# A change to a kernel

A Trainium2 kernel in raw Bass. Each change is traced through the code before it is run; then its result is given, and at the end why.

## The inputs

From the reference program:

~~~python
kernel_name = 'mk_decoder_preln_d1_seqx_r4_d9ed11'
~~~

The reference program's inputs, by name, type and shape:

~~~text
x: float32 [64, 128, 256]
ctx_1024: float32 [64, 128, 256]
L0_attn_qkv_w: float32 [256, 768]
L0_attn_qkv_b: float32 [768]
L0_attn_rq_w: float32 [256, 64]
L0_attn_rq_b: float32 [64]
L0_attn_rkv_w: float32 [256, 128]
L0_attn_rkv_b: float32 [128]
L0_attn_rout_w: float32 [64, 256]
L0_attn_rout_b: float32 [256]
L0_attn_out_w: float32 [256, 256]
L0_attn_out_b: float32 [256]
L0_attn_gl_w: float32 [16, 1]
L0_attn_gr_w: float32 [16, 1]
L0_xattn_Wq: float32 [256, 256]
L0_xattn_bq: float32 [256]
L0_xattn_Wk: float32 [256, 256]
L0_xattn_bk: float32 [256]
L0_xattn_Wv: float32 [256, 256]
L0_xattn_bv: float32 [256]
L0_xattn_gamma: float32 [256]
L0_xattn_beta: float32 [256]
L0_ffn_slot_init: float32 [64, 256]
L0_ffn_slot_scale: float32 [64, 1]
L0_ffn_w1: float32 [128, 512]
L0_ffn_b1: float32 [128]
L0_ffn_w2: float32 [64, 128]
L0_ffn_b2: float32 [64]
L0_ffn_gru_wih: float32 [768, 256]
L0_ffn_gru_whh: float32 [768, 256]
L0_ffn_gru_bih: float32 [768]
L0_ffn_gru_bhh: float32 [768]
L0_ffn_wv: float32 [256, 256]
L0_ffn_bv: float32 [256]
L0_ffn_wo: float32 [256, 256]
L0_ffn_bo: float32 [256]
L0_ffn_tau: float32 [1]
~~~

## The kernel

This version passes the check below. Parts that the changes do not touch are left out, as marked.

~~~python
from contextlib import ExitStack
import concourse.bass as bass
from concourse import mybir
F32 = mybir.dt.float32
BF16 = mybir.dt.bfloat16
ALU = mybir.AluOpType
ACT = mybir.ActivationFunctionType
AX = mybir.AxisListType
B, S, D = 64, 128, 256
C = D // 128
H, HD = 16, 16
LH, LAT = 4, S // 2
# ... lines 13 to 17 left out
SLOTS, TOPK = 64, 8
# ... lines 19 to 54 left out
def decoder(nc, a, out):
    with ExitStack() as ctx:
# ... lines 57 to 60 left out
        score_banks = ctx.enter_context(nc.psum_tensor("score_banks", [128, 4, 512], F32))
        bank = [score_banks[:, b, :] for b in range(4)]
# ... lines 63 to 66 left out
        ident_bf = sb("ident_bf", [128, 128], BF16)
        with ExitStack() as kept:
            cross = CrossWeights(nc, kept)
            with ExitStack() as scope:
                local_attention(nc, scope, sem, a, score_banks, side_banks, x_sb, ident, ident_bf, cross)
            slot_weights = SlotWeights(nc, kept, sem, a)
            with ExitStack() as scope:
                cross_attention(nc, scope, sem, a, score_banks, bank, x_sb, ident, ident_bf, cross, slot_weights)
            with ExitStack() as scope:
                slots(nc, scope, sem, a, out, bank, x_sb, ident, slot_weights)
class SlotWeights:
    def __init__(self, nc, scope, sem, a):
# ... lines 79 to 99 left out
        self.rows = [(self.b2, a["ffn_b2"]), (self.tau, a["ffn_tau"]), (self.b_ih, a["ffn_b_ih"]),
                     (self.b_hh, a["ffn_b_hh"]), (self.b_o, a["ffn_bo"])]
        self.slot = [(self.slot_init, a["ffn_slot_init"]), (self.slot_scale, a["ffn_slot_scale"])]
        self.all_loaded = 16 * (len(self.loads) + len(self.rows) + 2 * len(self.slot))
    def load(self, sp):
        for tile, src in self.loads:
            sp.dma_start(tile[:], src).then_inc(self.loaded, 16)
        for tile, src in self.rows:
            sp.dma_start(tile[:], src.partition_broadcast(128)).then_inc(self.loaded, 16)
        for k in range(2):
            half = slice(SLOTS * k, SLOTS * k + SLOTS)
            for tile, src in self.slot:
                sp.dma_start(tile[half, :], src).then_inc(self.loaded, 16)
class CrossWeights:
    def __init__(self, nc, scope):
# ... lines 115 to 122 left out
        self.mask = sb("mask_b", [128, 128], BF16)
# ... lines 124 to 129 left out
def local_attention(nc, scope, sem, a, score_banks, side_banks, x_sb, ident, ident_bf, cross):
# ... lines 131 to 136 left out
    HALF = LH * HD
# ... lines 138 to 155 left out
    mask = sb("mask", [128, 128], BF16)
# ... lines 157 to 177 left out
    sums = sb("sums", [128, 2, H])
# ... lines 179 to 235 left out
    with nc.Block() as block:
        @block.sync
        def _(sp):
# ... lines 239 to 263 left out
            sp.dma_start(w_rout[HD:HD + 1, 0:D], a["attn_rout_b"].unsqueeze(0)).then_inc(out_loaded, 16)
# ... lines 265 to 270 left out
            load_rows(cross.b_qk, a["xattn_qk_b"], cross_loaded)
            sp.dma_start(cross.w_v[:], a["xattn_v_w"]).then_inc(cross_loaded, 16)
            for tile, src in ((cross.b_v, a["xattn_v_b"]), (cross.gamma, a["xattn_gamma"]), (cross.beta, a["xattn_beta"])):
# ... lines 274 to 281 left out
        def _(pe):
# ... lines 283 to 290 left out
            def project(dst, e, first):
                for c in range(C):
                    mm = pe.matmul(dst[:, e * PT:e * PT + PT], w_qk[:, c, first + e, :], xn_t[:, c, :],
                                   start=(c == 0), stop=(c == C - 1), skip_group_check=True)
                return mm
            def project_k(at, e):
                if e == 0:
                    pe.wait_ge(xnT_ready, at.count(1, 1))
                    wait(pe, remote_ready, at.count(1, -1))
                    wait(pe, ls_step, at.count(3, -2))
                    if at.off == 0:
                        pe.wait_ge(weights_made, 1)
                project(k_bank, e, 2).then_inc(k_filled, 1)
            def project_q(at, e):
                project(q_bank, e, 0).then_inc(q_filled, 1)
            def project_lat(at):
# ... lines 307 to 310 left out
                for c in range(C):
                    for tt in range(2):
                        half = slice(HALF * tt, HALF * tt + HALF)
                        pe.matmul(lat_bank[half, 256:384], w_lat[:, c, 0:HALF], xn_t[:, c, S * tt:S * tt + S],
                                  start=(c == 0), stop=(c == C - 1), skip_group_check=True)
                for c in range(C):
                    for tt in range(2):
                        half = slice(HALF * tt, HALF * tt + HALF)
                        pe.matmul(lat_bank[half, 384:448], w_lat[:, c, HALF:], pooled[:, c, LAT * tt:LAT * tt + LAT],
                                  start=(c == 0), stop=(c == C - 1), skip_group_check=True)
                for c in range(C):
                    mm = pe.matmul(lat_bank[:, 448:512], pooled[:, c, :], w_v[:, c, VW:],
                                   start=(c == 0), stop=(c == C - 1), skip_group_check=True)
                mm.then_inc(lat_filled, 1)
            def project_v(at, tt):
                if tt == 0:
                    pe.wait_ge(k_ready, at.count(1, 1))
                    if at.off == 0:
                        pe.wait_ge(weights_made, 4)
                        pe.wait_ge(gates_step, 4)
                else:
                    pe.wait_ge(q_ready, at.count(1, 1))
                for c in range(C):
                    mm = pe.matmul(v_bank[tt][:, 0:VW], xn_t[:, c, S * tt:S * tt + S], w_v[:, c, 0:VW],
                                   start=(c == 0), stop=(c == C - 1), skip_group_check=True)
                mm.then_inc(v_filled, 1)
            def lat_scores(at):
# ... lines 338 to 342 left out
                for tt in range(2):
                    half = slice(HALF * tt, HALF * tt + HALF)
                    mm = pe.matmul(two_banks[:, tt, 0:LH * LAT], rq_f[half, :],
                                   rk_z[half, :, :].rearrange("p h l -> p (h l)"),
                                   start=True, stop=True, skip_group_check=True)
# ... lines 348 to 355 left out
            def lat_values(at):
                pe.wait_ge(lT_ready, at.count(1, 1))
                pe.wait_ge(rv_ready, at.count(1, 1))
                pe.wait_ge(maxT_ready, at.count(2, 2))
                pe.sem_inc(pe_turn, 1)
                for tt in range(2):
                    half = slice(LAT * tt, LAT * tt + LAT)
                    for h in range(LH):
                        mm = pe.matmul(lo_bank[tt][HW * h:HW * h + HW, 0:128], rv_heads[at.par][half, h, :],
                                       lat_t[half, h, :], start=True, stop=True, skip_group_check=True)
                mm.then_inc(lo_filled, 1)
            def remote_out(at):
                pe.wait_ge(lo_ready, at.count(2, 2))
                pe.wait_ge(ls_step, at.count(3, 4) if more(at) else at.count(3, 3))
                if at.off == 0:
                    pe.wait_ge(gates_step, 6)
                for tt in range(2):
                    mm = pe.matmul(two_banks[:, tt, 0:DG], lat_out[:, tt, :], w_rout[:],
                                   start=True, stop=True, skip_group_check=True)
                mm.then_inc(remote_filled, 1)
            def group(i):
                return slice(32 * i, 32 * i + 32)
            def half(i):
                return slice(64 * i, 64 * i + 64)
            def near_far(rows, i):
                return score_banks[rows, i, 0:384].rearrange("p (s k) -> p s k", s=2)
            def slot(i, j):
                return score_banks[:, i, 128 * j:128 * j + 128]
            def scores(at, tt):
                if tt == 0:
                    pe.wait_ge(q_ready, at.count(1, 1))
                    pe.wait_ge(k_ready, at.count(1, 1))
                    if at.off == 0:
                        pe.wait_ge(masks_made, 10)
                        pe.wait_ge(zeroed, 11)
                else:
                    pe.wait_ge(max_done, at.count(2, 1))
                    pe.sem_inc(pe_turn, 1)
                if tt == 0:
                    wait(pe, exp_done, at.count(2, 0))
                    pe.sem_inc(pe_turn, 1)
                for i in range(4):
                    for e in range(2):
                        rows = half((i + e) % 2)
                        pe.matmul(near_far(half(e), i)[:, :, 64:192], ident_bf[rows, rows],
                                  mask[rows, :].unsqueeze(1).to_broadcast([64, 2, 128]),
                                  start=True, stop=False, skip_group_check=True)
                for late in range(2):
                    for e in range(2):
                        for i in range(4):
                            mm = pe.matmul(near_far(half(e), i)[:, :, 128 * (1 - late):128 * (1 - late) + 64 * (1 + late)],
                                           q_f[at.par][group(i), e, S * tt + 64 * late:S * tt + 64 * late + 64],
                                           k_z[at.par][group(i), e, :, S * tt:S * tt + 64 * (1 + late)],
                                           start=False, stop=True, skip_group_check=True)
                mm.then_inc(sc_filled, 1)
            def max_transpose(at, tt):
                pe.wait_ge(max_step, at.count(4, 2 * tt + 2))
                if tt == 0:
                    wait(pe, av_ready, at.count(2, 0))
                elif more(at):
                    pe.wait_ge(rq_ready, at.count(1, 2))
                    pe.wait_ge(rk_ready, at.count(1, 2))
                    pe.wait_ge(rv_ready, at.count(1, 2))
                else:
                    pe.wait_ge(maxT_ready, at.count(2, 1))
                pe.transpose(maxT_bank[:].bitcast(BF16)[:, 0:128], max_part[:, tt, :], ident_bf[:]).then_inc(maxT_filled, 1)
            def scores_t(at, tt):
                if tt == 0:
                    pe.wait_ge(max_done, at.count(2, 2))
                else:
                    pe.wait_ge(exp_done, at.count(2, 1))
                toks = slice(S * tt, S * tt + S)
                for j in range(4):
                    for i in range(4):
                        pe.matmul(slot(i, j), k_z[at.par][group(i), j // 2, j % 2, toks],
                                  q_f[at.par][group(i), j // 2, toks], start=(j == 0), stop=False, skip_group_check=True)
                pe.wait_ge(maxT_ready, at.count(2, tt + 1))
                for j in range(4):
                    for i in range(4):
                        by_row = score_banks[:, i, :].rearrange("p (e j r) -> p j e r", e=2, j=4)
                        mm = pe.matmul(by_row[:, j], cross.slot_rows[group(i), j, :],
                                       max_t[group(i), tt, :].rearrange("p (e r) -> p e r", e=2),
                                       start=False, stop=True, skip_group_check=True)
                mm.then_inc(sct_filled, 1)
            def values(at, tt):
# ... lines 441 to 445 left out
                for h in range(H):
# ... lines 447 to 450 left out
                    mm = pe.matmul(av_bank[HW * j:HW * j + HW, 128 * g:128 * g + 128], v_heads[at.par][:, tt, h, :],
                                   probs_t[tt][:, 4 * g + slot_j, :], start=True, stop=True, skip_group_check=True)
# ... lines 453 to 460 left out
                    mm = pe.transpose(back_bank[:, 128 * g:128 * g + 128], av_t[tt][:, g, :], ident[:])
                mm.then_inc(back_filled, 1)
            def mix_transpose(at):
                pe.wait_ge(mixed, at.count(1, 1))
                pe.wait_ge(lo_ready, at.count(2, 4) if more(at) else at.count(2, 2))
                for tt in range(2):
                    for c in range(C):
                        mm = pe.transpose(mixT_bank[:, D * tt + 128 * c:D * tt + 128 * c + 128],
                                          mixed_x[:, tt, 128 * c:128 * c + 128], ident[:])
                mm.then_inc(mixT_filled, 1)
            def project_out(at):
                pe.wait_ge(mixT_ready, at.count(1, 1))
                for tt in range(2):
                    for c in range(C):
                        mm = pe.matmul(out_bank[:, D * tt:D * tt + D], mix_t[:, tt, c, :], w_out[:, c, :],
                                       start=(c == 0), stop=(c == C - 1), skip_group_check=True)
                mm.then_inc(out_filled, 1)
            def step(at):
                prev, old, following = at.back(), at.back(2), at.back(-1)
                if prev.real:
                    scores(prev, 0)
                if old.real:
                    back(old, 0)
                    values(old, 1)
                    remote_out(old)
                if prev.real:
                    scores(prev, 1)
                    max_transpose(prev, 0)
                if at.real:
                    project_k(at, 0)
                    project_k(at, 1)
                if old.real:
                    back(old, 1)
                if at.real:
                    project_q(at, 0)
                if prev.real:
                    scores_t(prev, 0)
                if at.real:
                    project_lat(at)
                    project_q(at, 1)
                if prev.real:
                    lat_transpose(prev)
                    max_transpose(prev, 1)
                if at.real:
                    project_v(at, 0)
                if prev.real:
                    scores_t(prev, 1)
                if prev.real:
                    lat_values(prev)
                if at.real:
                    project_v(at, 1)
                if following.real:
                    transpose_x(following)
                if prev.real:
                    values(prev, 0)
                if old.real:
                    mix_transpose(old)
                if at.real:
                    lat_scores(at)
                if old.real:
                    project_out(old)
            pe.wait_ge(ident_made, 2)
            transpose_x(At(0, 0))
            pairs(pe, step, TAIL, ahead=1)
        @block.scalar
        def _(act):
            def copy_xn(at):
                act.wait_ge(xnT_filled, at.count(1, 1))
                wait(act, v_filled, at.count(2, 0))
                nc.scalar.activation(xn_t[:].rearrange("p c t -> p (c t)"), xT_bank[:],
                                     ACT.Copy).then_inc(xnT_ready, 1)
            def evac_k(at):
# ... lines 533 to 536 left out
                for half in range(2):
                    for e in range(2):
                        ins = nc.scalar.activation(k_z[at.par][:, e, half, :], k_bank[:, e * PT:e * PT + PT], ACT.Identity,
                                                   bias=b_k[:, half, e:e + 1],
                                                   scale=cross.row_half[:, half:half + 1])
# ... lines 542 to 554 left out
            def copy_lat_t(at):
                act.wait_ge(lT_filled, at.count(1, 1))
                wait(act, lo_filled, at.count(1, 0))
                nc.scalar.activation(lat_t[:].rearrange("p h t -> p (h t)"), latT_bank[:], ACT.Copy).then_inc(lT_ready, 1)
# ... lines 559 to 564 left out
            def copy_remote(at):
                act.wait_ge(remote_filled, at.count(1, 1))
                wait(act, mixed, at.count(1, 0))
                nc.scalar.activation(remote[:], two_banks[:, :, 0:DG], ACT.Copy).then_inc(remote_ready, 1)
# ... lines 569 to 578 left out
                                     scale=SCALE).then_inc(exp_done, 1)
            def evac_av(at, tt):
                act.wait_ge(av_filled, at.count(2, tt + 1))
                wait(act, back_filled, at.count(2, tt - 1))
                nc.scalar.activation(av_t[tt][:].rearrange("p g t -> p (g t)"), av_bank[:],
                                     ACT.Copy).then_inc(av_ready, 1)
            def gate_tanh(at):
                act.wait_ge(z_ready, at.count(1, 1))
                wait(act, gate_ready, at.count(1, 0))
                nc.scalar.activation(gate_t[:], gate_z[:], ACT.Tanh, scale=0.5).then_inc(tanh_ready, 1)
            def copy_mix(at):
                act.wait_ge(mixT_filled, at.count(1, 1))
                wait(act, out_filled, at.count(1, 0))
                nc.scalar.activation(mix_t[:].rearrange("p t c n -> p (t c n)"), mixT_bank[:],
                                     ACT.Copy).then_inc(mixT_ready, 1)
            def by_group(w):
                return w[:].rearrange("p c g (hh d) -> p (c g) hh d", d=HD)
            def by_dim(w):
                return w[:].rearrange("p c g (d hh) -> p (c g) hh d", d=HD)
            def step(at):
                prev, old, following = at.back(), at.back(2), at.back(-1)
                if prev.real:
                    exp_lat(prev)
                if old.real:
                    evac_av(old, 1)
                    copy_remote(old)
                if prev.real:
                    copy_max(prev, 0)
                if at.real:
                    evac_k(at)
                if prev.real:
                    exp(prev, 0)
                if old.real:
                    gate_tanh(old)
                if prev.real:
                    copy_max(prev, 1)
                if at.real:
                    evac_q(at)
                if prev.real:
                    copy_lat_t(prev)
                if prev.real:
                    copy_lat_out(prev)
                    exp(prev, 1)
                if following.real:
                    copy_xn(following)
                if prev.real:
                    evac_av(prev, 0)
                if old.real:
                    copy_mix(old)
            act.wait_ge(qk_loaded, QK_LOADED)
            nc.scalar.activation(by_group(w_qk), by_dim(raw_qk), ACT.Copy).then_inc(weights_made, 1)
            copy_xn(At(0, 0))
            act.wait_ge(lat_loaded, LAT_LOADED)
            nc.scalar.activation(w_lat[:, :, HALF:], w_lat[:, :, HALF:], ACT.Copy, scale=0.5).then_inc(weights_made, 1)
            act.wait_ge(v_loaded, V_LOADED)
            nc.scalar.activation(w_v[:, :, VW:], raw_v[:, :, D:], ACT.Copy, scale=0.5).then_inc(weights_made, 1)
            nc.scalar.activation(w_v[:, :, 0:VW].rearrange("p c (h n) -> p c h n", n=HD + 1)[:, :, :, 0:HD],
                                 raw_v[:, :, 0:D].rearrange("p c (h n) -> p c h n", n=HD), ACT.Copy).then_inc(weights_made, 1)
            pairs(act, step, TAIL, ahead=1)
            act.wait_ge(cross_loaded, CROSS_LOADED)
            nc.scalar.activation(by_group(cross.w_qk), by_dim(raw_cross), ACT.Copy).then_inc(cross_made, 1)
            act.wait_ge(cross_made, 2)
        @block.vector
        def _(dve):
# ... lines 643 to 667 left out
            def evac_lat(at):
# ... lines 669 to 671 left out
                nc.vector.scalar_tensor_tensor(rk_z[:], lat_bank[:, 384:448].unsqueeze(1).to_broadcast([128, LH, LAT]),
                                               b_lat[:, 1:2], head_rows[:].unsqueeze(2).to_broadcast([128, LH, LAT]),
# ... lines 674 to 682 left out
            def lat_center(at):
                dve.wait_ge(ls_filled, at.count(1, 1))
                nc.vector.tensor_tensor(lat_masked[:].rearrange("p h t l -> p t h l"),
                                        two_banks[:, :, 0:LH * LAT].rearrange("p t (h l) -> p t h l", l=LAT),
                                        mask_lat[:].unsqueeze(1).to_broadcast([128, 2, LH, LAT]), ALU.add).then_inc(ls_step, 1)
# ... lines 688 to 692 left out
                nc.vector.tensor_tensor(lat_s[:].rearrange("p h t l -> p (h t) l"),
                                        lat_masked[:].rearrange("p h t l -> p (h t) l"),
                                        lat_max[:].rearrange("p h t -> p (h t)").unsqueeze(2)
                                        .to_broadcast([128, 2 * LH, LAT]), ALU.subtract).then_inc(ls_step, 1)
            def lat_norm(at):
# ... lines 698 to 704 left out
                nc.vector.scalar_tensor_tensor(lat_w[:].rearrange("p h t l -> p (h t) l"),
                                               lat_p[:].rearrange("p h t l -> p (h t) l"), lat_rows[:, 0:1],
                                               lat_inv[:].rearrange("p h t -> p (h t)").unsqueeze(2)
                                               .to_broadcast([128, 2 * LH, LAT]),
# ... lines 709 to 724 left out
            def normalise(at, tt):
# ... lines 726 to 733 left out
                nc.vector.tensor_tensor(heads(attn[:, tt, :], HD), src[:, :, 0:HD],
                                        inv[:, tt, :].unsqueeze(2).to_broadcast([128, H, HD]),
# ... lines 736 to 750 left out
            def gate_columns():
# ... lines 752 to 755 left out
                by_l = gate_l[:].unsqueeze(1).unsqueeze(1)
                nc.vector.tensor_tensor(products[:, 0:2], raw_v[:, :, 0:D].rearrange("p c (h n) -> p c h n", n=HD),
                                        by_l.to_broadcast([128, 2, H, HD]), ALU.mult)
                nc.vector.tensor_tensor(products[:, 2:3], raw_bv[:, 0:D].rearrange("p (h n) -> p h n", n=HD).unsqueeze(1),
                                        by_l.to_broadcast([128, 1, H, HD]), ALU.mult).then_inc(made_terms, 1)
# ... lines 761 to 766 left out
            def remote_columns():
                dve.wait_ge(out_loaded, OUT_LOADED)
                nc.vector.tensor_tensor(heads(gate_terms[:, 3, :], HD), heads(w_rout[:, 0:D], HD),
                                        gate_r[:].unsqueeze(1).to_broadcast([128, H, HD]), ALU.mult).then_inc(gates_step, 1)
                dve.wait_ge(gates_step, 5)
                nc.vector.tensor_reduce(w_rout[:, D:], heads(gate_terms[:, 3, :], HD), AX.X, ALU.add).then_inc(gates_step, 1)
            def step(at):
                prev, old = at.back(), at.back(2)
                following, second = at.back(-1), at.back(-2)
# ... lines 776 to 789 left out
                if following.real:
                    x_scale(following)
# ... lines 792 to 802 left out
                if following.real:
                    pool_tokens(following)
# ... lines 805 to 817 left out
            nc.vector.tensor_reduce(cross.row_half[:], ident[:].rearrange("p (i s d) -> p s i d", s=2, d=HD), AX.XY,
# ... lines 819 to 821 left out
            nc.vector.tensor_reduce(cross.row_slot[:], ident[:].rearrange("p (i r j) -> p j i r", i=4, j=4)[:, :, :, 0:2],
# ... lines 823 to 828 left out
            nc.vector.tensor_copy(cross.slot_rows[:], cross.row_slot[:].unsqueeze(2).to_broadcast([128, 4, 128])).then_inc(zeroed, 1)
            dve.wait_ge(qk_loaded, QK_LOADED)
            nc.vector.tensor_tensor(b_k[:], b_qk[:, 2:4].unsqueeze(1).to_broadcast([128, 2, 2]),
                                    cross.row_half[:].unsqueeze(2).to_broadcast([128, 2, 2]), ALU.mult).then_inc(bias_made, 1)
# ... lines 833 to 846 left out
            nc.vector.tensor_tensor(cross.b_k[:], cross.b_qk[:, 2:4].unsqueeze(1).to_broadcast([128, 2, 2]),
                                    cross.row_half[:].unsqueeze(2).to_broadcast([128, 2, 2]), ALU.mult).then_inc(cross_made, 1)
            dve.wait_ge(cross_made, 2)
        @block.gpsimd
        def _(pool):
            def x_pair(at):
                return x_sb[:, bass.ds(at.row, 2), :]
            def x_deviation(at):
                pool.wait_ge(ln_step, at.count(2, 2))
                nc.gpsimd.tensor_tensor(var_eps[:], moments[:, :, 1], cross.eps[:], ALU.add).then_inc(ln_eps, 1)
                pool.wait_ge(ln_eps, at.count(1, 1))
                nc.gpsimd.tensor_tensor(rstd[:], var_eps[:], cross.minus_half[:], ALU.pow).then_inc(ln_scaled, 1)
# ... lines 859 to 865 left out
            def bias_x(at):
# ... lines 867 to 869 left out
                nc.gpsimd.tensor_tensor(x_bias[:], x_pair(at), b_out[:].unsqueeze(1).to_broadcast([128, 2, D]),
# ... lines 871 to 876 left out
            def mix(at):
                pool.wait_ge(mix_step, at.count(2, 1))
                pool.wait_ge(gate_ready, at.count(1, 1))
                nc.gpsimd.tensor_tensor(gated[:].rearrange("p t (h n) -> p (t h) n", n=HD),
                                        less[:].rearrange("p t (h n) -> p (t h) n", n=HD),
                                        gate[:].rearrange("p t h -> p (t h)").unsqueeze(2)
                                        .to_broadcast([128, 2 * H, HD]), ALU.mult).then_inc(mix_step, 1)
# ... lines 884 to 899 left out
            nc.gpsimd.memset(cross.minus_half[:], -0.5)
            nc.gpsimd.memset(ones_sq[:], 1.0).then_inc(masks_made, 1)
            nc.gpsimd.memset(cross.eps[:], LN_EPS).then_inc(masks_made, 1)
            nc.gpsimd.memset(mask[:], 0.0).then_inc(masks_made, 1)
# ... lines 904 to 908 left out
            nc.gpsimd.tensor_copy(ident_bf[:], ident[:]).then_inc(ident_made, 1)
# ... lines 910 to 913 left out
            for r in range(2):
                pool.wait_ge(masks_made, 5 + r)
                rows = mask[64 * r:64 * r + 64]
                nc.gpsimd.affine_select(out=rows, in_=rows, pattern=[[0, 2], [-1, 64]], compare_op=ALU.is_ge,
                                        fill=NEG, base=-1, channel_multiplier=1).then_inc(masks_made, 1)
            pool.wait_ge(masks_made, 7)
            for r in range(2):
                nc.gpsimd.memset(mask[64 * r:64 * r + 1, 64:65], 0.0).then_inc(masks_made, 1)
# ... lines 922 to 924 left out
            nc.gpsimd.memset(cross.mask[:], 0.0).then_inc(cross_masked, 1)
            for r in range(2):
                pool.wait_ge(cross_masked, 1 + r)
                rows = cross.mask[64 * r:64 * r + 64]
                nc.gpsimd.affine_select(out=rows, in_=rows, pattern=[[0, 2], [-1, 64]], compare_op=ALU.is_ge,
# ... lines 930 to 932 left out
def cross_attention(nc, scope, sem, a, score_banks, bank, x_sb, ident, ident_bf, cross, slot_weights):
# ... lines 934 to 959 left out
    sums = sb("sums", [128, 2, H])
# ... lines 961 to 988 left out
    with nc.Block() as block:
# ... lines 990 to 1004 left out
        def _(pe):
# ... lines 1006 to 1013 left out
            def transpose_ctx(at):
                pe.wait_ge(ctx_loaded[at.par], at.turn(16, 16))
                wait(pe, v_ready, at.count(1, 0))
                for tt in range(2):
                    for c in range(C):
                        mm = pe.transpose(ctxT_bank[:, c * PT + tt * S:c * PT + tt * S + S],
                                          ctx_in[at.par][:, tt, 128 * c:128 * c + 128], ident[:])
                mm.then_inc(ctxT_filled, 1)
            def project(dst, e, first, src):
                for c in range(C):
                    mm = pe.matmul(dst[:, e * PT:e * PT + PT], cross.w_qk[:, c, first + e, :], src[:, c, :],
                                   start=(c == 0), stop=(c == C - 1), skip_group_check=True)
                return mm
            def project_k(at, e):
                if e == 0:
                    pe.wait_ge(ctxT_ready, at.count(1, 1))
                project(k_bank, e, 2, ctx_t).then_inc(k_filled, 1)
# ... lines 1031 to 1034 left out
            def project_v(at, tt):
                if tt == 0:
                    pe.wait_ge(k_ready, at.count(1, 1))
                for c in range(C):
                    mm = pe.matmul(v_bank[:, D * tt:D * tt + D], ctx_t[:, c, S * tt:S * tt + S], cross.w_v[:, c, :],
                                   start=(c == 0), stop=(c == C - 1), skip_group_check=True)
                mm.then_inc(v_filled, 1)
            def transpose_q(at):
                pe.wait_ge(q_ready, at.count(1, 1))
                wait(pe, attn_ready, at.count(2, -2))
                for tt in range(2):
                    for e in range(2):
                        mm = pe.transpose(qT_bank[:, D * tt + 128 * e:D * tt + 128 * e + 128],
                                          q_f[at.par][:, e, S * tt:S * tt + S], ident[:])
                mm.then_inc(qT_filled, 1)
            def group(i):
                return slice(32 * i, 32 * i + 32)
            def half(i):
                return slice(64 * i, 64 * i + 64)
            def near_far(rows, i):
                return score_banks[rows, i, 0:384].rearrange("p (s k) -> p s k", s=2)
            def slot(i, j):
                return score_banks[:, i, 128 * j:128 * j + 128]
            def scores(at, tt):
                if tt == 0:
                    pe.wait_ge(q_ready, at.count(1, 1))
                    pe.wait_ge(k_ready, at.count(1, 1))
                else:
                    pe.wait_ge(max_done, at.count(2, 1))
                    pe.sem_inc(pe_turn, 1)
                if tt == 0:
                    wait(pe, exp_done, at.count(2, 0))
                    pe.sem_inc(pe_turn, 1)
                for i in range(4):
                    for e in range(2):
                        rows = half((i + e) % 2)
                        pe.matmul(near_far(half(e), i)[:, :, 64:192], ident_bf[rows, rows],
                                  cross.mask[rows, :].unsqueeze(1).to_broadcast([64, 2, 128]),
                                  start=True, stop=False, skip_group_check=True)
                for late in range(2):
                    for e in range(2):
                        for i in range(4):
                            mm = pe.matmul(near_far(half(e), i)[:, :, 128 * (1 - late):128 * (1 - late) + 64 * (1 + late)],
                                           q_f[at.par][group(i), e, S * tt + 64 * late:S * tt + 64 * late + 64],
                                           k_z[at.par][group(i), e, :, S * tt:S * tt + 64 * (1 + late)],
                                           start=False, stop=True, skip_group_check=True)
                mm.then_inc(sc_filled, 1)
            def max_transpose(at, tt):
                pe.wait_ge(max_step, at.count(4, 2 * tt + 2))
                if tt == 0:
                    wait(pe, av_ready, at.count(2, 0))
                else:
                    pe.wait_ge(maxT_ready, at.count(2, 1))
                pe.transpose(maxT_bank[:].bitcast(BF16)[:, 0:128], max_part[:, tt, :], ident_bf[:]).then_inc(maxT_filled, 1)
            def scores_t(at, tt):
                if tt == 0:
                    pe.wait_ge(max_done, at.count(2, 2))
                else:
                    pe.wait_ge(exp_done, at.count(2, 1))
                toks = slice(S * tt, S * tt + S)
                for j in range(4):
                    for i in range(4):
                        pe.matmul(slot(i, j), k_z[at.par][group(i), j // 2, j % 2, toks],
                                  q_f[at.par][group(i), j // 2, toks], start=(j == 0), stop=False, skip_group_check=True)
                pe.wait_ge(maxT_ready, at.count(2, tt + 1))
                for j in range(4):
                    for i in range(4):
                        by_row = score_banks[:, i, :].rearrange("p (e j r) -> p j e r", e=2, j=4)
                        mm = pe.matmul(by_row[:, j], cross.slot_rows[group(i), j, :],
                                       max_t[group(i), tt, :].rearrange("p (e r) -> p e r", e=2),
                                       start=False, stop=True, skip_group_check=True)
                mm.then_inc(sct_filled, 1)
            def values(at, tt):
# ... lines 1108 to 1111 left out
                    pe.wait_ge(av_ready, at.count(2, 1))
                for h in range(H):
                    g, j = h // 4, h % 4
                    slot_j = 2 * (j % 2) + j // 2
                    if j == 0:
                        pe.wait_ge(masked, at.count(8, 4 * tt + g + 1))
                    mm = pe.matmul(av_bank[HW * j:HW * j + HW, 128 * g:128 * g + 128], v_heads[at.par][:, tt, h, :],
                                   probs_t[tt][:, 4 * g + slot_j, :], start=True, stop=True, skip_group_check=True)
                mm.then_inc(av_filled, 1)
            def back(at, tt):
                pe.wait_ge(av_ready, at.count(2, tt + 1))
                if tt == 0:
                    pe.wait_ge(qT_ready, at.count(1, 2 if more(at) else 1))
                else:
                    pe.wait_ge(attn_ready, at.count(2, 1))
                for g in range(4):
                    mm = pe.transpose(back_bank[:, 128 * g:128 * g + 128], av_t[tt][:, g, :], ident[:])
                mm.then_inc(back_filled, 1)
            def step(at):
                prev, old, following = at.back(), at.back(2), at.back(-1)
                if prev.real:
                    scores(prev, 0)
                if old.real:
                    back(old, 0)
                    values(old, 1)
                if at.real:
                    project_k(at, 0)
                if prev.real:
                    scores(prev, 1)
                    max_transpose(prev, 0)
                if old.real:
                    back(old, 1)
                if at.real:
                    project_k(at, 1)
                    project_q(at, 0)
                if prev.real:
                    scores_t(prev, 0)
                if at.real:
                    project_q(at, 1)
                    project_v(at, 0)
                if prev.real:
                    max_transpose(prev, 1)
                    scores_t(prev, 1)
                if at.real:
                    project_v(at, 1)
                    transpose_q(at)
                if following.real:
                    transpose_x(following)
                if prev.real:
                    values(prev, 0)
                if following.real:
                    transpose_ctx(following)
            pe.wait_ge(set_up, 4)
            transpose_ctx(At(0, 0))
            transpose_x(At(0, 0))
            pairs(pe, step, TAIL, ahead=1)
        @block.scalar
        def _(act):
            def copy_xn(at):
                act.wait_ge(xnT_filled, at.count(1, 1))
                wait(act, q_filled, at.count(2, 0))
                nc.scalar.activation(xn_t[:].rearrange("p c t -> p (c t)"), xT_bank[:],
                                     ACT.Copy).then_inc(xnT_ready, 1)
            def copy_ctx(at):
                act.wait_ge(ctxT_filled, at.count(1, 1))
                wait(act, v_filled, at.count(2, 0))
                nc.scalar.activation(ctx_t[:].rearrange("p c t -> p (c t)"), ctxT_bank[:],
                                     ACT.Copy).then_inc(ctxT_ready, 1)
            def evac_k(at):
                act.wait_ge(k_filled, at.count(2, 2))
                wait(act, sct_filled, at.count(2, -2))
                for half in range(2):
                    for e in range(2):
                        ins = nc.scalar.activation(k_z[at.par][:, e, half, :], k_bank[:, e * PT:e * PT + PT], ACT.Relu,
                                                   bias=cross.b_k[:, half, e:e + 1],
                                                   scale=cross.row_half[:, half:half + 1])
                ins.then_inc(k_ready, 1)
            def evac_q(at):
                act.wait_ge(q_filled, at.count(2, 2))
                wait(act, sct_filled, at.count(2, -2))
                for e in range(2):
                    ins = nc.scalar.activation(q_f[at.par][:, e, :], q_bank[:, e * PT:e * PT + PT], ACT.Relu,
                                               bias=cross.b_qk[:, e:e + 1])
                ins.then_inc(q_ready, 1)
            def relu_v(at):
                act.wait_ge(v_ready, at.count(1, 1))
                wait(act, av_filled, at.count(2, -2))
                nc.scalar.activation(v_heads[at.par][:, :, :, 0:HD], v_raw[:].rearrange("p t (h n) -> p t h n", n=HD),
                                     ACT.Relu).then_inc(v_relu, 1)
# ... lines 1201 to 1217 left out
                                     score_banks[:].rearrange("p b n -> p (b n)"), ACT.Exp,
                                     scale=SCALE).then_inc(exp_done, 1)
            def evac_av(at, tt):
                act.wait_ge(av_filled, at.count(2, tt + 1))
                wait(act, back_filled, at.count(2, tt - 1))
                nc.scalar.activation(av_t[tt][:].rearrange("p g t -> p (g t)"), av_bank[:],
                                     ACT.Copy).then_inc(av_ready, 1)
            def step(at):
                prev, old, following = at.back(), at.back(2), at.back(-1)
                if old.real:
                    evac_av(old, 1)
                if prev.real:
                    copy_max(prev, 0)
                if at.real:
                    evac_k(at)
                if prev.real:
                    exp(prev, 0)
                    copy_max(prev, 1)
                if at.real:
                    evac_q(at)
                if prev.real:
                    exp(prev, 1)
                if at.real:
                    copy_q_tok(at)
                    relu_v(at)
                if following.real:
                    copy_xn(following)
                if prev.real:
                    evac_av(prev, 0)
                if following.real:
                    copy_ctx(following)
            copy_ctx(At(0, 0))
            copy_xn(At(0, 0))
            pairs(act, step, TAIL, ahead=1)
        @block.vector
        def _(dve):
            def x_rows(at, tt):
                return x_sb[:, bass.ds(at.row + tt, 1), :].rearrange("p s d -> p (s d)")
            def norm_stats(src, stats, step):
                for tt in range(2):
                    ins = nc.vector.bn_stats(stats[:, tt, :], src(tt))
                ins.then_inc(step, 1)
            def norm_moments(moments, stats, step):
                for tt in range(2):
                    ins = nc.vector.bn_aggr(moments[:, tt, :], stats[:, tt, :])
                ins.then_inc(step, 1)
            def norm_scale(src, dst, moments, rstd, done):
                for tt in range(2):
                    ins = nc.vector.tensor_scalar(dst[:, tt, :], src(tt), moments[:, tt, 0:1], rstd[:, tt:tt + 1],
                                                  ALU.subtract, ALU.mult)
                ins.then_inc(done, 1)
            def x_stats(at):
                norm_stats(lambda tt: x_rows(at, tt), stats, ln_step)
            def x_moments():
# ... lines 1272 to 1291 left out
            def bias_v(at):
                dve.wait_ge(v_filled, at.count(2, 2))
                wait(dve, v_relu, at.count(1, 0))
                nc.vector.tensor_tensor(v_raw[:], v_bank[:].rearrange("p (t d) -> p t d", t=2),
                                        cross.b_v[:].unsqueeze(1).to_broadcast([128, 2, D]), ALU.add).then_inc(v_ready, 1)
            def normalise(at, tt):
# ... lines 1298 to 1304 left out
                nc.vector.tensor_tensor(attn[:, tt, :].rearrange("p (h n) -> p h n", n=HD), src[:, :, 0:HD],
                                        inv[:, tt, :].unsqueeze(2).to_broadcast([128, H, HD]),
# ... lines 1307 to 1316 left out
            def step(at):
                prev, old, older = at.back(), at.back(2), at.back(3)
                following, second = at.back(-1), at.back(-2)
# ... lines 1320 to 1331 left out
                if following.real:
                    x_scale(following)
# ... lines 1334 to 1361 left out
        def _(pool):
            def x_pair(at):
                return x_sb[:, bass.ds(at.row, 2), :]
            def one_over_deviation(at, moments, var_eps, rstd, step, with_eps, done):
                pool.wait_ge(step, at.count(2, 2))
                nc.gpsimd.tensor_tensor(var_eps[:], moments[:, :, 1], cross.eps[:], ALU.add).then_inc(with_eps, 1)
                pool.wait_ge(with_eps, at.count(1, 1))
                nc.gpsimd.tensor_tensor(rstd[:], var_eps[:], cross.minus_half[:], ALU.pow).then_inc(done, 1)
# ... lines 1370 to 1385 left out
            def scale_normed(at):
                pool.wait_ge(norm_ready, at.count(1, 1))
                nc.gpsimd.tensor_tensor(scaled[:], normed[:], cross.gamma[:].unsqueeze(1).to_broadcast([128, 2, D]),
                                        ALU.mult).then_inc(shift_step, 1)
                pool.wait_ge(shift_step, at.count(2, 1))
                nc.gpsimd.tensor_tensor(shifted[:], scaled[:], cross.beta[:].unsqueeze(1).to_broadcast([128, 2, D]),
# ... lines 1392 to 1411 left out
def slots(nc, scope, sem, a, out, bank, x_sb, ident, w):
# ... lines 1413 to 1471 left out
    with nc.Block() as block:
        @block.vector
        def _(dve):
# ... lines 1475 to 1481 left out
            nc.vector.tensor_copy(bv_cols[:], w.bv[:].unsqueeze(2).to_broadcast([128, C, 128])).then_inc(prep_v, 1)
# ... lines 1483 to 1508 left out
        def _(pe):
# ... lines 1510 to 1513 left out
            for c in range(C):
                mm = pe.matmul(bank[1][:, c:c + 1], slot0[0:SLOTS, 128 * c:128 * c + 128], mean_w[:],
                               start=True, stop=True, skip_group_check=True)
# ... lines 1517 to 1525 left out
            for d in range(C):
                for c in range(C):
                    pe.matmul(bank[5][:, D * d:D * d + D], w.wv[:, c, 128 * d:128 * d + 128], w.wo[:, c, :],
                              start=(c == 0), stop=(c == C - 1), skip_group_check=True)
# ... lines 1530 to 1550 left out
    with nc.Block() as block:
# ... lines 1552 to 1562 left out
        def _(pe):
            def slot_inputs(at):
                pe.wait_ge(alpha_ready, at.count(2, 2))
                wait(pe, giT_ready, at.count(1, 0))
                for tt in range(2):
                    half = slice(SLOTS * tt, SLOTS * tt + SLOTS)
                    mm = pe.matmul(in_bank[half, 0:XW], alpha[at.par][:, tt, half], xn[at.off % BY][:, tt, :],
                                   start=True, stop=True, skip_group_check=True)
                mm.then_inc(in_filled, 1)
            def route(at):
                pe.wait_ge(hid_ready, at.count(1, 1))
                wait(pe, logit_ready, at.count(1, 0))
                for tt in range(2):
                    mm = pe.matmul(logit_bank[:, SLOTS * tt:SLOTS * tt + SLOTS], h_t[:, S * tt:S * tt + S], w.w2[:],
                                   start=True, stop=True, skip_group_check=True)
# ... lines 1578 to 1621 left out
            def give_out(at):
# ... lines 1623 to 1625 left out
                for tt in range(2):
                    mm = pe.matmul(out_bank[:, D * tt:D * tt + D], alpha_t[at.off % BY][:, tt, :], slot_val[:],
                                   start=True, stop=True, skip_group_check=True)
# ... lines 1629 to 1682 left out
        def _(dve):
# ... lines 1684 to 1712 left out
            def route_logits(at):
                dve.wait_ge(logit_filled, at.count(1, 1))
                wait(dve, exp_ready, at.count(1, 0))
                nc.vector.scalar_tensor_tensor(logits[:], logit_bank[:, 0:2 * SLOTS].rearrange("p (t n) -> p t n", t=2),
                                               inv_tau[:, 0:1], w.b2[:].unsqueeze(1).to_broadcast([128, 2, SLOTS]),
# ... lines 1718 to 1766 left out
            def step(at):
                following, second = at.back(-1), at.back(-2)
                norms = at.real and following.real
                routed, fed, updated, given = (at.back(k) for k in (1, 2, 3, 4))
                if norms:
                    dve.wait_ge(ln_step, following.count(2, 1))
# ... lines 1773 to 1783 left out
                if at.real and second.real:
                    dve.wait_ge(ln_step, following.count(2, 2))
# ... lines 1786 to 1791 left out
                if norms:
                    norm_scale(following)
# ... lines 1794 to 1809 left out
        def _(pool):
# ... lines 1811 to 1825 left out
            def bias_x(at):
                wait(pool, y_ready, at.count(1, 0))
                nc.gpsimd.tensor_tensor(x_bias[:], x_sb[:, bass.ds(at.row, 2), :],
                                        w.b_o[:].unsqueeze(1).to_broadcast([128, 2, D]), ALU.add).then_inc(xb_ready, 1)
# ... lines 1830 to 1896 left out
~~~

## The check

Each version is built for the chip and then run in the instruction-level simulator with its race detector on. The run must end, and the outputs must be finite and agree with the reference within bounds. A version can fail by a data race, a semaphore race, a deadlock, NaN or inf, wrong values, a read of memory that it has not written, or a refusal by the build. The simulator fills memory that was never written with NaN and refuses most reads of bytes that still belong to an earlier tile.

## Change 1, to the kernel above

~~~diff
--- before.py
+++ after.py
@@ -394,12 +394,13 @@
                 if tt == 0:
                     wait(pe, exp_done, at.count(2, 0))
                     pe.sem_inc(pe_turn, 1)
-                for i in range(4):
+                for part in range(2):
                     for e in range(2):
-                        rows = half((i + e) % 2)
-                        pe.matmul(near_far(half(e), i)[:, :, 64:192], ident_bf[rows, rows],
-                                  mask[rows, :].unsqueeze(1).to_broadcast([64, 2, 128]),
-                                  start=True, stop=False, skip_group_check=True)
+                        for i in range(4):
+                            r = (i + part) % 4
+                            pe.matmul(near_far(half(e), i)[:, :, 64:192], ident_bf[group(r), half(r // 2)],
+                                      mask[group(r), :].unsqueeze(1).to_broadcast([32, 2, 128]),
+                                      start=(part == 0), stop=False, skip_group_check=True)
                 for late in range(2):
                     for e in range(2):
                         for i in range(4):
@@ -1065,12 +1066,13 @@
                 if tt == 0:
                     wait(pe, exp_done, at.count(2, 0))
                     pe.sem_inc(pe_turn, 1)
-                for i in range(4):
+                for part in range(2):
                     for e in range(2):
-                        rows = half((i + e) % 2)
-                        pe.matmul(near_far(half(e), i)[:, :, 64:192], ident_bf[rows, rows],
-                                  cross.mask[rows, :].unsqueeze(1).to_broadcast([64, 2, 128]),
-                                  start=True, stop=False, skip_group_check=True)
+                        for i in range(4):
+                            r = (i + part) % 4
+                            pe.matmul(near_far(half(e), i)[:, :, 64:192], ident_bf[group(r), half(r // 2)],
+                                      cross.mask[group(r), :].unsqueeze(1).to_broadcast([32, 2, 128]),
+                                      start=(part == 0), stop=False, skip_group_check=True)
                 for late in range(2):
                     for e in range(2):
                         for i in range(4):
~~~

### Trace

1. The diff in order.
 - Hunk 1, `local_attention`, PE `scores`: the 8 mask matmuls (K=64) become 16 with K=32. Loop order is part, e, i. The stationary operand is `ident_bf[group(r), half(r // 2)]`, the moving operand is `mask[group(r), :]`, and `start=(part == 0)`. Outputs are still `near_far(half(e), i)[:, :, 64:192]` in banks 0 to 3 of `score_banks`.
 - Hunk 2, `cross_attention`, PE `scores`: the same, with `cross.mask`.
 - No semaphore line changes.

2. Names and shapes. `group` and `half` are defined in both PE blocks ahead of `scores`. The local `rows` goes away. Its only uses in `scores` were the removed lines, since `near_far` has its own parameter of that name. For r=3, `group(3)` is 96:128 and `half(1)` is 64:128, so the stationary operand is [32, 64]. The moving operand is `[32, 2, 128]`, 256 columns. The output is 64 partitions by 2 by 128, also 256 columns. K is 32 on both inputs and M is 64. Both inputs start at partition 32r, which is a legal row tile, and the output starts at 0 or 64. The following scores matmuls use the same geometry: `q_f[at.par][group(i), e, ...]` with 64 columns, into `half(e)`.

3. Does the pair of parts rebuild the old mask? The old product was I(64) times 64 mask rows.
 - i=0: part 0 has r=0, stationary `ident_bf[0:32, 0:64]`, ones at local columns 0..31, so mask rows 0..31 reach output rows 0..31 and rows 32..63 receive zero. Part 1 has r=1, `ident_bf[32:64, 0:64]`, ones at local columns 32..63, so rows 32..63 receive mask rows 32..63.
 - i=1: r=1 then r=2. The second is `ident_bf[64:96, 64:128]`, ones at local columns 0..31, with mask rows 64..95.
 - i=2: r=2, then r=3 with `ident_bf[96:128, 64:128]`, ones at 32..63.
 - i=3: r=3 then r=0. The second fills 0..31.
 Consecutive r always have opposite parity, modulo 4 included, so each output row receives exactly one mask row plus a zero.

4. Mixing groups from both halves of the mask (i=1 takes rows 32..63 and 64..95) needs the two 64-row halves to be equal. The builders loop `for r in range(2)` on `mask[64 * r:64 * r + 64]` with the same pattern, base and multiplier, and then `memset(mask[64 * r:64 * r + 1, 64:65], 0.0)` on both. The removed `rows = half((i + e) % 2)` sent either half to the same role depending on i and e, which already required equality. For `cross.mask` the closing lines are left out, but its removed use demanded the same equality. The added zero products are 0 times a finite NEG or 0, so no NaN arises, and NEG + 0 in fp32 is exact.

5. Accumulation bits. The Trainium skill's PSUM page says a first matmul clears the bits of the 2 KiB bank on the quadrants it writes, and a later one without the flag adds where bits are set and overwrites where they are clear. For bank 0:
 - Part 0, e=0 clears quadrants 0 and 1, then sets columns 64:192 and 256:384 on all 64 rows, the zero rows included.
 - Part 0, e=1 clears only quadrants 2 and 3, so the first half keeps its bits.
 - Part 1, e=0 and e=1 have `start=False` and add on exactly those columns.
 Could a part-0 start come after a part-1 add in the same bank and half? The outermost loop is part, so all 8 starts issue before the first add, and TensorE matmuls start and complete in program order.

6. The state before the scores pass. Columns 64:192 of each s block hold the mask with bits set; columns 0:64 have clear bits. With late=0, k columns 128:192 are written and add to the mask. With late=1, k columns 0:128 are written: 0:64 overwrite and 64:128 add. That is what the old pass left as well, because the set columns are the same. Stale numbers in 0:64 are never added.

7. Row tiles. The skill warns that two TensorE writes from different row tiles into one bank and quadrant at once collide. Bank 0, half 0 now receives row tile 0 (part 0), row tile 1 (part 1), then row tile 0 (scores). Can they overlap?
 - Issue positions: part 0 e=0 i=0..3 are 0..3, e=1 are 4..7, part 1 e=0 are 8..11.
 - Position 8 uses array tile row 1, columns 0..63, which position 1 used with the same 256 columns. It cannot stream until position 1 has finished there, and position 0 ends no later than position 1, by in-order completion.
 - Positions 9 and 10 need rows 2 and 3, used by positions 2 and 3, and write banks 1 and 2, last written by positions 1 and 2.
 - Position 11 uses row 0 and writes bank 3, last written by position 3. It starts after position 10, which itself waited for position 3's array tile.
 - The e=1 set runs the same way on columns 64..127.

8. The handover to scores. Position 16 is late=0, e=0, i=0: row 0, bank 0, half 0. The prior writer of that bank and half is position 8. Row 0, columns 0..63 was last busy with position 11, which ends after position 8. Position 17 uses row 1 on bank 1, prior writer position 9; it follows position 16 and so also position 11. Position 19 uses row 3 on bank 3, prior writer position 11, already past. Position 8 beside position 4 would share bank 0 but lie in different quadrants, with different column tiles, which the skill measures as clean.

9. Ordering with other engines. PE waits for `masks_made` 10, `zeroed` 11, `q_ready`, `k_ready`, and `exp_done` or `max_done` before the first matmul of `scores`, and these remain ahead of the added ones. `sc_filled` is incremented by the last scores matmul, which completes after all 16 mask matmuls, so the readers of the banks remain ordered. `ident_bf` is read at off-diagonal columns such as `[32:64, 0:32]`; the full-tile copy `tensor_copy(ident_bf[:], ident[:])` writes them, and PE waits `ident_made` 2 at its start. The old 64-wide slice also read them. No count depends on the number of mask matmuls.

10. Weighing. The riskiest new access is the part-1 add from another row tile into a bank and half just started by part 0. `start=(part == 0)` with part outermost, and eight matmuls between the two writes on a busy array tile, close it. The mask sum is exact, the waits are unaltered and the operand geometry equals that of the scores pass. The forecast is a pass.

Verdict before the run: it passes the check (chance of passing: 91 in 100).

### Result

The version failed with a data race.

~~~text
PsumBankConflict: PSUM bank conflict (core 0): PE WRITE(score_banks) and the earlier PE WRITE(score_banks) both use PSUM bank 0, partitions 0-31, and nothing orders them: the earlier instruction is PE instruction #33 and engine PE is only synchronized with PE instructions through #30. PSUM collision: two Tensor Engine matmuls from different row tiles (stationary operands at SBUF partitions 0 and 32, tiling mode 32x64) write the same PSUM bank quadrant (partitions 0-63 and 0-63) without ordering. The PE array runs different row tiles of one tiling mode concurrently; on trn2 this is NRT error 1004 (PSUM_COLLISION) at 4 or more fp32 columns per matmul and silently wrong sums at 1-2 columns.
Prior Instruction I-197 :  PE Matmult out=[dt.float32@score_banks_set+64:[[2048, 64], [192, 2], [1, 128]]] in=[dt.bfloat16@a_mask_set:[[128, 32], [0, 2], [1, 128]], dt.bfloat16@ident_bf_set:[[128, 32], [1, 64]]] start_tensor_calc=True stop_tensor_calc=False tile_size=(32, 64) tile_position=(0, 0) 
Current Instruction I-205 :  PE Matmult out=[dt.float32@score_banks_set+64:[[2048, 64], [192, 2], [1, 128]]] in=[dt.bfloat16@a_mask_set+4096:[[128, 32], [0, 2], [1, 128]], dt.bfloat16@ident_bf_set+4096:[[128, 32], [1, 64]]] start_tensor_calc=False stop_tensor_calc=False tile_size=(32, 64) tile_position=(32, 0) 
~~~

## Trying a fix

The message pairs I-197, PE #33, at row tile 0, with I-205 at row tile 32. Both have tile size (32, 64) and write bank 0, partitions 0-63, columns 64:192 and 256:384. These are part 0 and part 1 for e=0, i=0, eight matmuls apart. Step 7 raised this pair and dismissed it through array occupancy and queue order, but PE is synchronized only through #30, and neither orders different row tiles. `r = (i + part) % 4` with a 64-column output set it off. The handover has the same slip: part 1 uses tile (i + 1) % 4 and `scores` tile i, both 32x64. The cross copy repeats both. A repair must give each mask row tile its own quadrant; a semaphore would need further counts.

~~~diff
--- before.py
+++ after.py
@@ -399,7 +399,7 @@
                         for i in range(4):
                             r = (i + part) % 4
-                            pe.matmul(near_far(half(e), i)[:, :, 64:192], ident_bf[group(r), half(r // 2)],
+                            pe.matmul(near_far(group(2 * e + r % 2), i)[:, :, 64:192], ident_bf[group(r), group(r)],
                                       mask[group(r), :].unsqueeze(1).to_broadcast([32, 2, 128]),
-                                      start=(part == 0), stop=False, skip_group_check=True)
+                                      start=True, stop=False, skip_group_check=True)
                 for late in range(2):
                     for e in range(2):
@@ -1071,7 +1071,7 @@
                         for i in range(4):
                             r = (i + part) % 4
-                            pe.matmul(near_far(half(e), i)[:, :, 64:192], ident_bf[group(r), half(r // 2)],
+                            pe.matmul(near_far(group(2 * e + r % 2), i)[:, :, 64:192], ident_bf[group(r), group(r)],
                                       cross.mask[group(r), :].unsqueeze(1).to_broadcast([32, 2, 128]),
-                                      start=(part == 0), stop=False, skip_group_check=True)
+                                      start=True, stop=False, skip_group_check=True)
                 for late in range(2):
                     for e in range(2):
~~~

Consecutive r have opposite parity, so the sixteen K=32 matmuls write each of the sixteen bank quadrants once. Each start clears and sets only its own quadrant, and no mask add remains. The chief risk is the handover from 32x32 masks to 32x64 scores on other row tiles. The passing kernel went from 64x64 to 32x64 there without a wait, and the message limits the hazard to one tiling mode. No count changes, so a pass is likely. Chance of passing: 88 in 100.

The patched version passed the check.

The run confirms, in both copies together, that one mask writer per bank quadrant and the change from 32x32 to 32x64 satisfy the check; the patched version was not run on a chip. The patch cures the fault, keeping K=32 and sixteen matmuls but giving up the accumulating parts and the tiling mode shared with `scores`. "A repair must" is false: a semaphore wait between differing row tiles would serve too.

## Why change 1 failed

The deciding rule is in the message and the Trainium skill's PSUM page: different row tiles of one mode must not write one bank and quadrant without synchronization. Before the change, one K=64 mask matmul wrote each bank half, and the mask and scores differed in mode.

The skill page measures error 1004 when such writes meet. Whether these two would meet on a chip is not run and not settled.

The trace in hindsight. Step 7 found the exact pair and closed it with "It cannot stream until position 1 has finished there". The TensorE page says that one matmul's drain overlaps the next one's fill, so use of the same array tile does not show that the earlier matmul has finished. In-order completion was taken as protection, yet the PSUM page leaves ordering between row tiles to software. Step 10 repeats this as "eight matmuls between the two writes"; positions 0 and 8 have seven between them, and none of them is a wait. The test was to list the row tiles per bank half: r = i, then (i+1) % 4, then i again, all 32x64, with no wait.

Step 8 reused the same argument for the handover to scores, a second pair under the same rule; in the patched version the tiling mode changes there. Step 8 also called position 8 beside position 4 "measures as clean". That measurement pairs different engines. These are row tiles 1 and 0 as well as different column tiles, and the AWS sentence that the PSUM page quotes bars different row tiles from one bank at the same time, while the measured row-tile error and the message concern one bank quadrant. The patched masks, like the old ones, still come from two row tiles per bank, in different quadrants; the check accepts this, and no chip run here settles it.

The mask arithmetic in step 3 and the bits in step 5 hold.

To carry over. When a change moves matmul operands to other start partitions, as a split contraction does, list the row tile and tiling mode of every write to each PSUM bank and quadrant. Two row tiles of one mode that write the same bank and quadrant need synchronization; queue order, or other matmuls in between, does not supply it.
